# A change to a kernel

A Trainium2 kernel in raw Bass. Each change is traced through the code before it is run; then its result is given, and at the end why.

## The inputs

From the reference program:

~~~python
kernel_name = 'mk_flamingo_gated_d1_seqx_r4_f5d297'
~~~

The reference program's inputs, by name, type and shape:

~~~text
x: float32 [4, 512, 512]
ctx_512: float32 [4, 512, 128]
g_xattn: float32 [1]
g_ffn: float32 [1]
L0_xattn_W: float32 [1, 256]
L0_xattn_b: float32 [1]
L0_ffn_w1: float32 [1408, 512]
L0_ffn_w2: float32 [1408, 512]
L0_ffn_w3: float32 [512, 1408]
~~~

## The kernel

This version passes the check below. Lines that stand in the diff are not repeated here, as marked.

~~~python
from contextlib import ExitStack
import concourse.bass as bass
from concourse import mybir
ALU = mybir.AluOpType
ACT = mybir.ActivationFunctionType
F32 = mybir.dt.float32
F16 = mybir.dt.float16
AX_X = mybir.AxisListType.X
P = 128
BANK = 512
LN_EPS = 1e-5
RMS_EPS = 1e-6
QUANT_EPS = 1e-5
# ... lines 14 to 19 stand in the diff
    DC = ctx_in.shape[2]
    H = w1.shape[0]
    T = B * N // P
    TB = N // P
    KD = D // P
    KH = H // P
    CHUNKS = [(c, min(c + BANK, H)) for c in range(0, H, BANK)]
    NC = len(CHUNKS)
    WCOUNT = float(H * D)
    x_t = x.rearrange("b (t p) d -> (b t) p d", p=P)
    out_t = out.rearrange("b (t p) d -> (b t) p d", p=P)
    ctx_t = ctx_in.rearrange("b (t p) d -> b p t d", p=P)
    w_t = [w1.rearrange("(t p) d -> p t d", p=P), w2.rearrange("(t p) d -> p t d", p=P),
           w3.rearrange("(t p) h -> p t h", p=P)]
    W_ROWS = [KH, KH, KD]
    PIECES = [[(0, 3), (3, 6), (6, 9), (9, 11)], [(0, 3), (3, 6), (6, 9), (9, 11)],
              [(0, 1), (1, 2), (2, 3), (3, 4)]]
    NP = 4
    GROUPS = [(j, min(j + 2, KH)) for j in range(0, KH, 2)]
    NG = len(GROUPS)
    HALVES = [(0, 8), (8, KH)]
    es = ExitStack()
    with es:
        def sb(name, shape, dt=F32):
            return es.enter_context(nc.sbuf_tensor(name, shape, dt))
        def sem(name):
            return es.enter_context(nc.semaphore(name))
# ... lines 47 to 61 stand in the diff
        th_ring = sb("th_ring", [P, 2, D])
        x1_all = sb("x1_all", [P, T, D])
        xn_ring = sb("xn_ring", [P, 4, D])
        xqT = sb("xqT", [P, 4, KD, P], F16)
        raw_room = sb("raw_room", [P, KH * D])
        raw2 = sb("raw2", [P, KH * D])
        raw3 = sb("raw3", [P, KH * D])
        h_ring = raw_room[:, 0:3 * H].rearrange("p (s h) -> p s h", s=3)
        hqT = raw_room[:, 3 * H:4 * H].bitcast(F16).rearrange("p (s k t) -> p s k t", s=2, k=KH)
        raw = [raw_room[:, :].rearrange("p (t d) -> p t d", d=D), raw2[:, :].rearrange("p (t d) -> p t d", d=D),
               raw3[:, :].rearrange("p (t h) -> p t h", h=H)]
        raw_low = [raw_room[:, :].bitcast(F16).rearrange("p (t d u) -> p t d u", d=D, u=2)[:, :, :, 0],
                   raw2[:, :].bitcast(F16).rearrange("p (t d u) -> p t d u", d=D, u=2)[:, :, :, 0],
                   raw3[:, :].bitcast(F16).rearrange("p (t h u) -> p t h u", h=H, u=2)[:, :, :, 0]]
# ... lines 76 to 120 stand in the diff
        w_in = [[sem(f"w_in{w}_{i}") for i in range(NP)] for w in range(3)]
        consts = sem("consts")
        gates_th = sem("gates_th")
        smalls_v = sem("smalls_v")
        smalls_p = sem("smalls_p")
        wj_ready = sem("wj_ready")
        t_ready = sem("t_ready")
        ctxT_ps = sem("ctxT_ps")
        ctxT_sb = sem("ctxT_sb")
        sj_ps = sem("sj_ps")
        sj_sb = sem("sj_sb")
        si_ps = sem("si_ps")
        si_sb = sem("si_sb")
# ... lines 134 to 159 stand in the diff
        out_done = sem("out_done")
        out_st = [sem(f"out_st{i}") for i in range(2)]
        block = es.enter_context(nc.Block())
        @block.sync
        def _(sp):
            def load_x(i):
                if i >= 4:
                    sp.wait_ge(x1_done, i - 3)
                sp.dma_start(x_ring[:, i % 4, :], x_t[i]).then_inc(x_in[i % 4], 16)
# ... lines 169 to 191 stand in the diff
                if t >= 2:
                    sp.wait_ge(out_done, t - 1)
                    sp.dma_start(out_t[t - 2], out_ring[:, t % 2, :]).then_inc(out_st[t % 2], 16)
            for s in range(2):
                sp.wait_ge(out_st[s], 16 * (T // 2))
        @block.gpsimd
        def _(pool):
            g = nc.gpsimd
            chain = [0]
            def link(ins):
# ... lines 202 to 288 stand in the diff
                for n, (lo, hi) in enumerate(GROUPS):
                    k = w * NG + n
                    act.wait_ge(wT_ps, k + 1)
                    m = hi - lo
                    if w < 2:
                        dst = wT[w][:, :, lo * P:hi * P]
                        src = ps_tr16[k % 2][:, 0:m * KD * P].rearrange("p (k c) -> p k c", k=KD)
                    else:
                        dst = wT[2][:, lo:hi, :]
                        src = ps_tr16[k % 2][:, 0:m * D].rearrange("p (k c) -> p k c", k=m)
                    s.activation(dst, src, ACT.Copy, bias=-OFFSET).then_inc(wT_sb, 1)
# ... lines 300 to 311 stand in the diff
                act.wait_ge(xT_ps, i + 1)
                s.activation(xqT[:, i % 4, :, :], ps_x16[:, 0:D].rearrange("p (k c) -> p k c", k=KD), ACT.Copy,
                             bias=-OFFSET).then_inc(xT_sb, 1)
            def silu(i, c):
# ... lines 316 to 327 stand in the diff
                    act.wait_ge(h_sq_done, t - 1)
                else:
                    act.wait_ge(w_abs_done, 3 * NP)
                s.activation(junk[:, t % 2, 0:H], h_ring[:, t % 3, :], ACT.Square,
                             accum_out=h_sq[:, t:t + 1]).then_inc(h_sq_done, 1)
            def evac_h(t):
                for m, (lo, hi) in enumerate(HALVES):
                    act.wait_ge(hT_ps, 2 * t + m + 1)
                    if m == 0 and t >= 2:
                        act.wait_ge(y_ps, t - 1)
# ... lines 338 to 377 stand in the diff
            v = nc.vector
            chain = [0]
            def link(ins):
# ... lines 381 to 530 stand in the diff
            def transpose_w(w):
                for n, (lo, hi) in enumerate(GROUPS):
# ... lines 533 to 539 stand in the diff
                    else:
                        blocks = [(t, j) for j in range(lo, hi) for t in range(KD)]
                    for t, d in blocks:
                        last = m.transpose(ps_tr16[k % 2][:, at:at + P], raw_low[w][:, t, d * P:(d + 1) * P], ident16[:, :])
                        at += P
                    last.then_inc(wT_ps, 1)
            xn_low = xn_ring[:, :, :].bitcast(F16).rearrange("p s (d u) -> p s d u", u=2)[:, :, :, 0]
            h_low = raw_room[:, 0:3 * H].bitcast(F16).rearrange("p (s h u) -> p s h u", s=3, u=2)[:, :, :, 0]
            def transpose_x(i):
                if i >= 1:
                    pe.wait_ge(xT_sb, i)
                pe.wait_ge(xq_done, i + 1)
                for k in range(KD):
                    last = m.transpose(ps_x16[:, k * P:(k + 1) * P], xn_low[:, i % 4, k * P:(k + 1) * P], ident16[:, :])
                last.then_inc(xT_ps, 1)
            def product(i, c, w, bank, free, done):
                n = NC * i + c
                lo, hi = CHUNKS[c]
                if n >= 2:
                    pe.wait_ge(free, n - 1)
                for k in range(KD):
                    last = m.matmul(bank[n % 2][:, 0:hi - lo], xqT[:, i % 4, k, :], wT[w][:, k, lo:hi],
                                    start=(k == 0), stop=(k == KD - 1))
                last.then_inc(done, 1)
            def gate_product(i, c):
                if c == 0:
                    pe.wait_ge(xT_sb, i + 1)
                product(i, c, 0, ps_gate, silu_done, gate_ps)
            def up_product(i, c):
                product(i, c, 1, ps_up, h_done, up_ps)
            def transpose_h(t):
                pe.wait_ge(hq_done, t + 1)
                for n, (lo, hi) in enumerate(HALVES):
                    if t >= 1:
                        pe.wait_ge(hT_sb, 2 * t - 1 + n)
                    for k in range(lo, hi):
                        last = m.transpose(ps_tr16[n][:, (k - lo) * P:(k - lo + 1) * P],
                                           h_low[:, t % 3, k * P:(k + 1) * P], ident16[:, :])
                    last.then_inc(hT_ps, 1)
            def last_product(t):
                if t >= 1:
                    pe.wait_ge(out_done, t)
                for k in range(KH):
                    if k in (0, 8):
# ... lines 584 to 612 stand in the diff
_INS = ['x', 'ctx_512', 'g_xattn', 'g_ffn', 'L0_xattn_W', 'L0_xattn_b', 'L0_ffn_w1', 'L0_ffn_w2', 'L0_ffn_w3']
_OUTS = [((4, 512, 512), 'float32')]
def kernel(**inputs):
    import numpy as _np
    import concourse.bacc as _bacc
    from concourse import mybir as _mybir
    from concourse.bass_utils import run_bass_kernel_spmd as _run
    nc = _bacc.Bacc("TRN2", target_bir_lowering=False, num_devices=1)
    arrays, args = {}, []
    for name in _INS:
        a = _np.ascontiguousarray(inputs[name])
        arrays[f"in_{name}_dram"] = a
        args.append(nc.dram_tensor(f"in_{name}_dram", a.shape, _mybir.dt.from_np(a.dtype), kind="ExternalInput").ap())
    for i, (shape, dtype) in enumerate(_OUTS):
        dt = _mybir.dt.from_np(_np.dtype(dtype))
        args.append(nc.dram_tensor(f"out_{i}_dram", shape, dt, kind="ExternalOutput").ap())
    flamingo_gated_ffn(nc, *args)
    r = _run(nc, [arrays], core_ids=[0])
    return r.results[0]["out_0_dram"]
~~~

## The check

Each version is built for the chip and then run in the instruction-level simulator with its race detector on. The run must end, and the outputs must be finite and agree with the reference within bounds. A version can fail by a data race, a semaphore race, a deadlock, NaN or inf, wrong values, a read of memory that it has not written, or a refusal by the build. The simulator fills memory that was never written with NaN and refuses most reads of bytes that still belong to an earlier tile. The race detector takes semaphore waits and drains, with what follows from them, as order. Queue order serves between TensorE's matmuls and transposes, except in the row-tile case below; on another engine it does not order a compute instruction's write after an earlier compute instruction's read, whatever the distance. It also counts as data races, when nothing orders them, two engines on one PSUM bank and 32-partition quadrant, reads included; two matmuls from different row tiles of one tiling mode into one bank and quadrant; and two Pool instructions in which different Q7 cores both read or both write the same 16 partitions, the cores being counted from each operand's start partition. A wait on an engine's compute instruction covers its earlier compute instructions. Most reads of SBUF or PSUM bytes last written under another tensor's name are refused, padding included.

## Change 1, to the kernel above

~~~diff
--- before.py
+++ after.py
@@ -14,6 +14,7 @@
 QMAX = 127.0
 OFFSET = 1536.0
 ROUND = float(2 ** 23 + 0x406600)
+PRE = 3
 AHEAD = 3
 def flamingo_gated_ffn(nc, x, ctx_in, g_xattn, g_ffn, W, b, w1, w2, w3, out):
     B, N, D = x.shape
@@ -47,15 +48,14 @@
         ident16 = sb("ident16", [P, P], F16)
         ident32 = sb("ident32", [P, P])
         ones = sb("ones", [P, P])
-        minus_half = sb("minus_half", [P, 2])
-        minus_one = sb("minus_one", [P, 1])
+        minus_half = sb("minus_half", [P, 1])
         w_cols = sb("w_cols", [P, 2])
         wj_wide = sb("wj_wide", [P, P])
         b_col = sb("b_col", [P, 1])
         g_cols = sb("g_cols", [P, 2])
         t_cols = sb("t_cols", [P, 2])
         t03 = sb("t03", [P, 1])
-        t04 = sb("t04", [P, 1])
+        t04 = sb("t04", [P, 2])
         sj_wide = sb("sj_wide", [P, B, N])
         si_half = sb("si_half", [P, T])
         x_ring = sb("x_ring", [P, 4, D])
@@ -76,45 +76,47 @@
         wT = [sb("w1T", [P, KD, H], F16), sb("w2T", [P, KD, H], F16), sb("w3T", [P, KH, D], F16)]
         g_ring = sb("g_ring", [P, 4 * H])
         gate = g_ring[:, :].rearrange("p (s h) -> p s h", s=4)
-        ctx_sb = g_ring[:, 0:T * DC].rearrange("p (t d) -> p t d", d=DC)
-        ctxT = g_ring[:, T * DC:T * DC + B * N].rearrange("p (b n) -> p b n", b=B)
+        ctx_sb = raw3[:, 0:T * DC].rearrange("p (t d) -> p t d", d=DC)
+        ctxT = raw3[:, T * DC:T * DC + B * N].rearrange("p (b n) -> p b n", b=B)
         junk = sb("junk", [P, 2, 3 * D], F16)
+        junk_x = sb("junk_x", [P, 2, D], F16)
         out_ring = sb("out_ring", [P, 2, D])
-        bn = sb("bn", [P, 2, T, 6])
+        bn = sb("bn", [P, T, 6])
         ln1 = sb("ln1", [P, T, 2])
-        ln2 = sb("ln2", [P, T, 2])
-        p_a = sb("p_a", [P, T])
-        p_u = sb("p_u", [P, T])
+        ln1_ve = sb("ln1_ve", [P, T])
+        ln1_r = sb("ln1_r", [P, T])
+        ln1_nu = sb("ln1_nu", [P, T])
         slope = sb("slope", [P, T])
         icept = sb("icept", [P, T])
-        p_m = sb("p_m", [P, T])
-        p_v = sb("p_v", [P, T])
+        x1_sum = sb("x1_sum", [P, T])
+        x1_sq = sb("x1_sq", [P, T])
+        x1_ve = sb("x1_ve", [P, T])
         rnorm = sb("rnorm", [P, T])
         neg_mean = sb("neg_mean", [P, T])
         x_max = sb("x_max", [P, T])
-        x_lim = sb("x_lim", [P, T])
-        x_rec = sb("x_rec", [P, T])
+        x_step = sb("x_step", [P, T])
         x_scale = sb("x_scale", [P, T])
-        gate_deq = sb("gate_deq", [P, T])
-        up_deq = sb("up_deq", [P, T])
+        deq = sb("deq", [P, T, 2])
         h_sq = sb("h_sq", [P, T])
         h_max = sb("h_max", [P, T])
         h_ms = sb("h_ms", [P, T])
         h_r = sb("h_r", [P, T])
-        h_lim = sb("h_lim", [P, T])
-        h_rec = sb("h_rec", [P, T])
+        h_floor = sb("h_floor", [P, T])
+        h_step = sb("h_step", [P, T])
         h_scale = sb("h_scale", [P, T])
+        h_norm_step = sb("h_norm_step", [P, T])
         h_deq = sb("h_deq", [P, T])
         w_abs = sb("w_abs", [P, 3, NP])
         w_tot = sb("w_tot", [P, 3])
-        w_inv = sb("w_inv", [P, 3])
-        w_ninv = sb("w_ninv", [P, 3])
+        w_step = sb("w_step", [P, 3])
+        w_neg = sb("w_neg", [P, 3])
         w_scale = sb("w_scale", [P, 3])
-        w_deq = sb("w_deq", [P, 3])
+        w3_deq = sb("w3_deq", [P, 1])
         ps = [es.enter_context(nc.psum_tensor(f"ps{i}", [P, BANK], F32)) for i in range(8)]
         ps_gate, ps_up, ps_tr, ps_x, ps_y = ps[0:2], ps[2:4], ps[4:6], ps[6], ps[7]
         ps_tr16 = [t[:, :].bitcast(F16) for t in ps_tr]
         ps_x16 = ps_x[:, :].bitcast(F16)
+        w_cols_in = sem("w_cols_in")
         small_in = sem("small_in")
         ctx_ld = [sem(f"ctx_ld{i}") for i in range(B)]
         x_in = [sem(f"x_in{i}") for i in range(4)]
@@ -134,26 +136,31 @@
         w_abs_done = sem("w_abs_done")
         w_sum_ps = sem("w_sum_ps")
         w_scaled = sem("w_scaled")
-        w_q = [sem(f"w_q{w}") for w in range(3)]
+        w_clip = sem("w_clip")
+        w_q = sem("w_q")
         wT_ps = sem("wT_ps")
         wT_sb = sem("wT_sb")
         stats1 = sem("stats1")
-        affine = sem("affine")
+        affine_done = sem("affine_done")
+        slopes = sem("slopes")
         tanh_done = sem("tanh_done")
         x1_done = sem("x1_done")
-        stats2 = sem("stats2")
+        x1_sq_done = sem("x1_sq_done")
         xn_done = sem("xn_done")
+        x_scaled = sem("x_scaled")
         xq_done = sem("xq_done")
         xT_ps = sem("xT_ps")
         xT_sb = sem("xT_sb")
-        gate_scale = sem("gate_scale")
+        deq_done = sem("deq_done")
         gate_ps = sem("gate_ps")
         silu_done = sem("silu_done")
         up_ps = sem("up_ps")
         h_done = sem("h_done")
         h_sq_done = sem("h_sq_done")
-        h_max_done = sem("h_max_done")
+        h_floored = sem("h_floored")
+        h_scaled = sem("h_scaled")
         hq_done = sem("hq_done")
+        h_deq_done = sem("h_deq_done")
         hT_ps = sem("hT_ps")
         hT_sb = sem("hT_sb")
         y_ps = sem("y_ps")
@@ -169,23 +176,29 @@
             def load_w(w):
                 for k, (lo, hi) in enumerate(PIECES[w]):
                     sp.dma_start(raw[w][:, lo:hi, :], w_t[w][:, lo:hi, :]).then_inc(w_in[w][k], 16)
+            def load_ctx(n):
+                sp.dma_start(ctx_sb[:, n * TB:(n + 1) * TB, :], ctx_t[n]).then_inc(ctx_ld[n], 16)
             w_halves = W.rearrange("o (a d) -> a d o", a=2)
-            sp.dma_start(w_cols[:, 0:1], w_halves[0]).then_inc(small_in, 16)
-            sp.dma_start(w_cols[:, 1:2], w_halves[1]).then_inc(small_in, 16)
-            sp.dma_start(b_col[:, :], b.rearrange("(o a) -> o a", o=1).broadcast_to([P, 1])).then_inc(small_in, 16)
+            sp.dma_start(w_cols[:, 0:1], w_halves[0]).then_inc(w_cols_in, 16)
+            sp.dma_start(w_cols[:, 1:2], w_halves[1]).then_inc(w_cols_in, 16)
+            load_ctx(0)
             sp.dma_start(g_cols[:, 0:1], g_xattn.rearrange("(o a) -> o a", o=1).broadcast_to([P, 1])).then_inc(small_in, 16)
             sp.dma_start(g_cols[:, 1:2], g_ffn.rearrange("(o a) -> o a", o=1).broadcast_to([P, 1])).then_inc(small_in, 16)
-            for n in range(B):
-                sp.dma_start(ctx_sb[:, n * TB:(n + 1) * TB, :], ctx_t[n]).then_inc(ctx_ld[n], 16)
+            sp.dma_start(b_col[:, :], b.rearrange("(o a) -> o a", o=1).broadcast_to([P, 1])).then_inc(small_in, 16)
             load_x(0)
             load_x(1)
             load_w(0)
             load_x(2)
             load_x(3)
+            for n in range(1, B):
+                load_ctx(n)
             load_w(1)
+            load_x(4)
+            load_x(5)
+            sp.wait_ge(si_ps, 2)
             load_w(2)
-            for i in range(4, 8):
-                load_x(i)
+            load_x(6)
+            load_x(7)
             for t in range(T + 2):
                 if t + 8 < T:
                     load_x(t + 8)
@@ -202,87 +215,105 @@
                 chain[0] += 1
                 ins.then_inc(smalls_p, 1)
                 pool.wait_ge(smalls_p, chain[0])
+            g.memset(ones[:, :], 1.0).then_inc(consts, 1)
+            link(g.memset(ident32[:, :], 0.0))
+            g.affine_select(out=ident32[:, :], in_=ident32[:, :], compare_op=ALU.not_equal, fill=1.0,
+                            base=0, pattern=[[-1, P]], channel_multiplier=1).then_inc(consts, 1)
             link(g.memset(ident16[:, :], 0.0))
-            link(g.memset(ident32[:, :], 0.0))
             g.affine_select(out=ident16[:, :], in_=ident16[:, :], compare_op=ALU.not_equal, fill=1.0,
                             base=0, pattern=[[-1, P]], channel_multiplier=1).then_inc(consts, 1)
-            g.affine_select(out=ident32[:, :], in_=ident32[:, :], compare_op=ALU.not_equal, fill=1.0,
-                            base=0, pattern=[[-1, P]], channel_multiplier=1).then_inc(consts, 1)
-            g.memset(ones[:, :], 1.0).then_inc(consts, 1)
             link(g.memset(minus_half[:, :], -0.5))
-            link(g.memset(minus_one[:, :], -1.0))
-            def normalise_x(i):
-                pool.wait_ge(stats1, i + 2)
+            def slope_x(i):
+                c = slice(i, i + 1)
+                pool.wait_ge(stats1, i + 1)
+                link(g.tensor_scalar(ln1_ve[:, c], ln1[:, c, 1], LN_EPS, None, ALU.add))
+                link(g.tensor_tensor(ln1_r[:, c], ln1_ve[:, c], minus_half[:, :], ALU.pow))
                 if i == 0:
                     pool.wait_ge(t_ready, 1)
-                c = slice(i, i + 2)
-                link(g.tensor_scalar(p_a[:, c], ln1[:, c, 1], LN_EPS, None, ALU.add))
-                link(g.tensor_tensor(p_v[:, c], p_a[:, c], minus_half[:, 0:2], ALU.pow))
-                link(g.tensor_scalar(p_u[:, c], p_v[:, c], t04[:, 0:1], None, ALU.mult))
-                link(g.tensor_scalar(slope[:, c], p_u[:, c], 1.0, None, ALU.add))
-                link(g.tensor_tensor(p_m[:, c], ln1[:, c, 0], p_u[:, c], ALU.mult))
-                link(g.tensor_scalar(icept[:, c], p_m[:, c], -1.0, t03[:, 0:1], ALU.mult, ALU.add))
-                for k in (i, i + 1):
-                    xs = x_ring[:, k % 4, :]
-                    g.tensor_scalar(xs, xs, slope[:, k:k + 1], icept[:, k:k + 1], ALU.mult, ALU.add).then_inc(affine, 1)
+                link(g.tensor_scalar(ln1_nu[:, c], ln1_r[:, c], t04[:, 1:2], None, ALU.mult))
+                g.tensor_scalar(slope[:, c], ln1_r[:, c], t04[:, 0:1], 1.0, ALU.mult, ALU.add).then_inc(slopes, 1)
+                g.tensor_scalar(icept[:, c], ln1[:, c, 0], ln1_nu[:, c], t03[:, 0:1], ALU.mult,
+                                ALU.add).then_inc(slopes, 1)
             def normalise_x1(i):
-                pool.wait_ge(stats2, i + 2)
-                c = slice(i, i + 2)
-                link(g.tensor_scalar(p_a[:, c], ln2[:, c, 1], 1.0 + RMS_EPS, RMS_EPS * LN_EPS, ALU.mult, ALU.add))
-                link(g.tensor_tensor(rnorm[:, c], p_a[:, c], minus_half[:, 0:2], ALU.pow))
-                link(g.tensor_scalar(neg_mean[:, c], ln2[:, c, 0], -1.0, None, ALU.mult))
+                c = slice(i, i + 1)
+                pool.wait_ge(x1_done, i + 1)
+                g.tensor_scalar(neg_mean[:, c], x1_sum[:, c], -1.0 / D, None, ALU.mult)
+                pool.wait_ge(x1_sq_done, i + 1)
+                link(g.tensor_scalar(x1_ve[:, c], x1_sq[:, c], (1.0 + RMS_EPS) / D ** 3, RMS_EPS * LN_EPS, ALU.mult, ALU.add))
+                link(g.tensor_tensor(rnorm[:, c], x1_ve[:, c], minus_half[:, :], ALU.pow))
                 if i >= 4:
-                    pool.wait_ge(xT_ps, i - 2)
-                for k in (i, i + 1):
-                    g.tensor_scalar(xn_ring[:, k % 4, :], x1_all[:, k, :], neg_mean[:, k:k + 1], rnorm[:, k:k + 1],
-                                    ALU.add, ALU.mult).then_inc(xn_done, 1)
-            def quantise_w(w):
-                pool.wait_ge(w_scaled, w + 1)
-                for lo, hi in PIECES[w]:
-                    v = raw[w][:, lo:hi, :]
-                    link(g.tensor_scalar(v, v, w_inv[:, w:w + 1], w_ninv[:, w:w + 1], ALU.min, ALU.max))
-                    g.tensor_scalar(v, v, w_scale[:, w:w + 1], ROUND, ALU.mult, ALU.add).then_inc(w_q[w], 1)
-            def quantise_h(t):
+                    pool.wait_ge(xT_ps, i - 3)
+                g.tensor_scalar(xn_ring[:, i % 4, :], x1_all[:, i, :], neg_mean[:, c], rnorm[:, c],
+                                ALU.add, ALU.mult).then_inc(xn_done, 1)
+            def round_x(i):
+                pool.wait_ge(x_scaled, i + 1)
+                xs = xn_ring[:, i % 4, :]
+                g.tensor_scalar(xs, xs, x_scale[:, i:i + 1], ROUND, ALU.mult, ALU.add).then_inc(xq_done, 1)
+            def round_w(w):
+                for n, (lo, hi) in enumerate(GROUPS if w < 2 else PIECES[w]):
+                    pool.wait_ge(w_clip, w * NG + n + 1)
+                    r = raw[w][:, lo:hi, :]
+                    g.tensor_scalar(r, r, w_scale[:, w:w + 1], ROUND, ALU.mult, ALU.add).then_inc(w_q, 1)
+            def floor_h(t):
                 c = slice(t, t + 1)
                 pool.wait_ge(h_sq_done, t + 1)
                 link(g.tensor_scalar(h_ms[:, c], h_sq[:, c], 1.0 / H, RMS_EPS, ALU.mult, ALU.add))
-                link(g.tensor_tensor(h_r[:, c], h_ms[:, c], minus_half[:, 0:1], ALU.pow))
-                pool.wait_ge(h_max_done, t + 1)
-                link(g.tensor_scalar(h_lim[:, c], h_max[:, c], h_r[:, c], QUANT_EPS, ALU.mult, ALU.max))
-                link(g.tensor_tensor(h_rec[:, c], h_lim[:, c], minus_one[:, 0:1], ALU.pow))
-                link(g.tensor_scalar(h_scale[:, c], h_rec[:, c], h_r[:, c], QMAX, ALU.mult, ALU.mult))
+                link(g.tensor_tensor(h_r[:, c], h_ms[:, c], minus_half[:, :], ALU.pow))
+                g.tensor_scalar(h_floor[:, c], h_ms[:, c], h_r[:, c], QUANT_EPS / QMAX, ALU.mult,
+                                ALU.mult).then_inc(h_floored, 1)
+            def round_h(t):
+                c = slice(t, t + 1)
+                pool.wait_ge(h_scaled, t + 1)
+                r = h_ring[:, t % 3, :]
+                g.tensor_scalar(r, r, h_scale[:, c], ROUND, ALU.mult, ALU.add).then_inc(hq_done, 1)
                 if t == 0:
                     pool.wait_ge(w_scaled, 3)
-                link(g.tensor_scalar(h_deq[:, c], h_lim[:, c], w_deq[:, 2:3], None, ALU.mult))
-                v = h_ring[:, t % 3, :]
-                g.tensor_scalar(v, v, h_scale[:, c], ROUND, ALU.mult, ALU.add).then_inc(hq_done, 1)
-            for i in (0, 2):
-                normalise_x(i)
-            for i in (0, 2):
+                g.tensor_scalar(h_deq[:, c], h_step[:, c], h_r[:, c], w3_deq[:, 0:1], ALU.mult,
+                                ALU.mult).then_inc(h_deq_done, 1)
+            for i in (0, 1):
+                slope_x(i)
+            for i in (0, 1):
                 normalise_x1(i)
-            normalise_x(4)
-            quantise_w(2)
+            for i in (0, 1):
+                round_x(i)
+            round_w(0)
+            for i in (2, 3):
+                slope_x(i)
+            for i in (2, 3):
+                normalise_x1(i)
+            for i in (2, 3):
+                round_x(i)
+            slope_x(4)
+            round_w(1)
             normalise_x1(4)
-            for t in range(T):
-                if t % 2 == 0 and t + 6 < T:
-                    normalise_x(t + 6)
+            slope_x(5)
+            round_w(2)
+            for t in range(T + 1):
                 if t >= 1:
-                    quantise_h(t - 1)
-                if t % 2 == 1 and t + 5 < T:
+                    round_h(t - 1)
+                if t + 4 < T:
+                    round_x(t + 4)
+                if t + 5 < T:
                     normalise_x1(t + 5)
-            quantise_h(T - 1)
+                if t + 6 < T:
+                    slope_x(t + 6)
+                if t < T:
+                    floor_h(t)
         @block.scalar
         def _(act):
             s = nc.scalar
-            act.wait_ge(small_in, 80)
-            s.activation(t_cols[:, :], g_cols[:, :], ACT.Tanh).then_inc(gates_th, 1)
+            def evac_ctx(n):
+                act.wait_ge(ctxT_ps, n + 1)
+                s.activation(ctxT[:, n, :], ps_up[0][:, :], ACT.Copy).then_inc(ctxT_sb, 1)
+                act.wait_ge(sj_ps, n + 1)
+                s.activation(sj_wide[:, n, :], ps_up[1][:, :], ACT.Copy).then_inc(sj_sb, 1)
             def sum_w(w):
                 for k, (lo, hi) in enumerate(PIECES[w]):
-                    act.wait_ge(w_in[w][k], 16)
-                    v = raw[w][:, lo:hi, :]
                     n = w * NP + k
                     if n >= 2:
                         act.wait_ge(w_abs_done, n - 1)
+                    act.wait_ge(w_in[w][k], 16)
+                    v = raw[w][:, lo:hi, :]
                     j = junk[:, n % 2, 0:(hi - lo) * v.shape[2]].rearrange("p (t d) -> p t d", t=hi - lo)
                     s.activation(j, v, ACT.Abs, accum_out=w_abs[:, w, k:k + 1]).then_inc(w_abs_done, 1)
             def evac_w(w):
@@ -300,12 +331,22 @@
             def score(i):
                 if i >= 2:
                     act.wait_ge(x1_done, i - 1)
-                if i == 0:
-                    act.wait_ge(si_sb, 1)
                 if i % TB == 0:
                     act.wait_ge(sj_sb, i // TB + 1)
+                if i == 0 or i == TB:
+                    act.wait_ge(si_sb, i // TB + 1)
                 s.activation(th_ring[:, i % 2, :], sj_wide[:, i // TB, :], ACT.Tanh, bias=si_half[:, i:i + 1],
                              scale=0.5).then_inc(tanh_done, 1)
+            def affine_x(i):
+                act.wait_ge(slopes, 2 * i + 2)
+                xs = x_ring[:, i % 4, :]
+                s.activation(xs, xs, ACT.Identity, bias=icept[:, i:i + 1], scale=slope[:, i:i + 1]).then_inc(affine_done, 1)
+            def deviations(i):
+                act.wait_ge(x1_done, i + 1)
+                if i >= 2:
+                    act.wait_ge(x1_sq_done, i - 1)
+                s.activation(junk_x[:, i % 2, :], x1_all[:, i, :], ACT.Square, bias=x1_sum[:, i:i + 1],
+                             scale=-float(D), accum_out=x1_sq[:, i:i + 1]).then_inc(x1_sq_done, 1)
             def evac_x(i):
                 if i >= 4:
                     act.wait_ge(up_ps, NC * (i - 3))
@@ -316,12 +357,12 @@
                 n = NC * i + c
                 lo, hi = CHUNKS[c]
                 if c == 0:
-                    act.wait_ge(gate_scale, i + 1)
+                    act.wait_ge(deq_done, min(i + 1, PRE) if i < PRE else i + 2)
                 if i >= 4:
                     act.wait_ge(h_done, n - 4 * NC + 1)
                 act.wait_ge(gate_ps, n + 1)
                 s.activation(gate[:, i % 4, lo:hi], ps_gate[n % 2][:, 0:hi - lo], ACT.Silu,
-                             scale=gate_deq[:, i:i + 1]).then_inc(silu_done, 1)
+                             scale=deq[:, i, 0:1]).then_inc(silu_done, 1)
             def square(t):
                 act.wait_ge(h_done, NC * (t + 1))
                 if t >= 2:
@@ -338,40 +379,66 @@
                     s.activation(hqT[:, t % 2, lo:hi, :],
                                  ps_tr16[m][:, 0:(hi - lo) * P].rearrange("p (k c) -> p k c", k=hi - lo), ACT.Copy,
                                  bias=-OFFSET).then_inc(hT_sb, 1)
-            for n in range(B):
-                act.wait_ge(ctxT_ps, n + 1)
-                s.activation(ctxT[:, n, :], ps_tr[n % 2][:, :], ACT.Copy).then_inc(ctxT_sb, 1)
-            for n in range(B):
-                act.wait_ge(sj_ps, n + 1)
-                s.activation(sj_wide[:, n, :], ps_gate[n % 2][:, :], ACT.Copy).then_inc(sj_sb, 1)
+            act.wait_ge(consts, 1)
+            s.activation(junk_x[:, 1, 0:1], ones[:, 0:1], ACT.Silu).then_inc(gates_th, 1)
+            act.wait_ge(small_in, 48)
+            act.wait_ge(gates_th, 1)
+            s.activation(t_cols[:, :], g_cols[:, :], ACT.Tanh).then_inc(gates_th, 1)
+            evac_ctx(0)
             score(0)
             score(1)
+            affine_x(0)
+            affine_x(1)
+            deviations(0)
+            deviations(1)
             sum_w(0)
+            evac_x(0)
+            evac_x(1)
             score(2)
             score(3)
-            for i in range(4):
-                evac_x(i)
             evac_w(0)
+            affine_x(2)
+            affine_x(3)
+            for c in range(NC):
+                silu(0, c)
+            deviations(2)
+            deviations(3)
+            for c in range(NC):
+                silu(1, c)
             sum_w(1)
-            for i in range(AHEAD):
-                for c in range(NC):
-                    silu(i, c)
+            evac_ctx(1)
+            evac_ctx(2)
+            evac_ctx(3)
+            evac_x(2)
+            evac_x(3)
+            for c in range(NC):
+                silu(2, c)
             score(4)
+            affine_x(4)
             evac_w(1)
+            deviations(4)
+            sum_w(2)
             score(5)
-            sum_w(2)
-            evac_w(2)
             for t in range(T):
-                for c in range(NC):
-                    if t + AHEAD < T:
-                        silu(t + AHEAD, c)
+                if t + 5 < T:
+                    affine_x(t + 5)
+                if t + AHEAD < T:
+                    silu(t + AHEAD, 0)
+                if t + 5 < T:
+                    deviations(t + 5)
+                if t + AHEAD < T:
+                    silu(t + AHEAD, 1)
                 if t + 4 < T:
                     evac_x(t + 4)
                 if t >= 1:
                     evac_h(t - 1)
+                if t + AHEAD < T:
+                    silu(t + AHEAD, 2)
                 square(t)
                 if t + 6 < T:
                     score(t + 6)
+                if t == 0:
+                    evac_w(2)
             evac_h(T - 1)
         @block.vector
         def _(dve):
@@ -381,150 +448,148 @@
                 chain[0] += 1
                 ins.then_inc(smalls_v, 1)
                 dve.wait_ge(smalls_v, chain[0])
-            def moments(src, dst, part, done):
-                link(v.bn_stats(part, src))
-                v.bn_aggr(dst, part).then_inc(done, 1)
             def stats_x(i):
                 dve.wait_ge(x_in[i % 4], 16 * (i // 4 + 1))
-                moments(x_ring[:, i % 4, :], ln1[:, i, :], bn[:, 0, i, :], stats1)
+                link(v.bn_stats(bn[:, i, :], x_ring[:, i % 4, :]))
+                v.bn_aggr(ln1[:, i, :], bn[:, i, :]).then_inc(stats1, 1)
             def make_x1(i):
-                dve.wait_ge(affine, i + 1)
+                dve.wait_ge(affine_done, i + 1)
                 dve.wait_ge(tanh_done, i + 1)
-                ins = v.scalar_tensor_tensor(out=x1_all[:, i, :], in0=th_ring[:, i % 2, :], scalar=t03[:, 0:1],
-                                             in1=x_ring[:, i % 4, :], op0=ALU.mult, op1=ALU.add)
-                ins.then_inc(x1_done, 1)
-                dve.wait_ge(x1_done, i + 1)
-                moments(x1_all[:, i, :], ln2[:, i, :], bn[:, 1, i, :], stats2)
-            def quantise_x(i):
-                for k in (i, i + 1):
-                    dve.wait_ge(xn_done, k + 1)
-                    ins = v.tensor_reduce(out=x_max[:, k:k + 1], in_=xn_ring[:, k % 4, :], axis=AX_X, op=ALU.max,
-                                          apply_absolute_value=True)
-                link(ins)
-                c = slice(i, i + 2)
-                link(v.tensor_scalar(x_lim[:, c], x_max[:, c], QUANT_EPS, None, ALU.max))
-                link(v.reciprocal(x_rec[:, c], x_lim[:, c]))
-                link(v.tensor_scalar(x_scale[:, c], x_rec[:, c], QMAX, None, ALU.mult))
-                for k in (i, i + 1):
-                    xs = xn_ring[:, k % 4, :]
-                    v.tensor_scalar(xs, xs, x_scale[:, k:k + 1], ROUND, ALU.mult, ALU.add).then_inc(xq_done, 1)
+                v.scalar_tensor_tensor(out=x1_all[:, i, :], in0=th_ring[:, i % 2, :], scalar=t03[:, 0:1],
+                                       in1=x_ring[:, i % 4, :], op0=ALU.mult, op1=ALU.add,
+                                       accum_out=x1_sum[:, i:i + 1]).then_inc(x1_done, 1)
+            def scale_x(i):
+                c = slice(i, i + 1)
+                dve.wait_ge(xn_done, i + 1)
+                link(v.tensor_reduce(out=x_max[:, c], in_=xn_ring[:, i % 4, :], axis=AX_X, op=ALU.max,
+                                     apply_absolute_value=True))
+                link(v.tensor_scalar(x_step[:, c], x_max[:, c], 1.0 / QMAX, QUANT_EPS / QMAX, ALU.mult, ALU.max))
+                v.reciprocal(x_scale[:, c], x_step[:, c]).then_inc(x_scaled, 1)
             def scale_w(w):
                 dve.wait_ge(w_sum_ps, w + 1)
                 link(v.reduce_sum(w_tot[:, w:w + 1], ps_y[:, w * NP:(w + 1) * NP], AX_X))
-                link(v.tensor_scalar(w_inv[:, w:w + 1], w_tot[:, w:w + 1], 1.0 / WCOUNT, QUANT_EPS, ALU.mult, ALU.max))
-                link(v.reciprocal(w_scale[:, w:w + 1], w_inv[:, w:w + 1]))
+                link(v.tensor_scalar(w_step[:, w:w + 1], w_tot[:, w:w + 1], 1.0 / WCOUNT, QUANT_EPS, ALU.mult, ALU.max))
                 if w == 2:
-                    link(v.tensor_scalar(w_deq[:, 2:3], w_inv[:, 2:3], 1.0 / QMAX, t_cols[:, 1:2], ALU.mult, ALU.mult))
-                else:
-                    link(v.tensor_scalar(w_deq[:, w:w + 1], w_inv[:, w:w + 1], 1.0 / QMAX, None, ALU.mult))
-                v.tensor_scalar(w_ninv[:, w:w + 1], w_inv[:, w:w + 1], -1.0, None, ALU.mult).then_inc(w_scaled, 1)
+                    v.tensor_scalar(w3_deq[:, 0:1], w_step[:, 2:3], t_cols[:, 1:2], None, ALU.mult)
+                v.reciprocal(w_scale[:, w:w + 1], w_step[:, w:w + 1])
+                v.tensor_scalar(w_neg[:, w:w + 1], w_step[:, w:w + 1], -1.0, None, ALU.mult).then_inc(w_scaled, 1)
                 dve.wait_ge(w_scaled, w + 1)
-            def quantise_w(w):
-                for lo, hi in GROUPS:
+            def clip_w(w):
+                for lo, hi in (GROUPS if w < 2 else PIECES[w]):
                     r = raw[w][:, lo:hi, :]
-                    link(v.tensor_scalar(r, r, w_inv[:, w:w + 1], w_ninv[:, w:w + 1], ALU.min, ALU.max))
-                    v.tensor_scalar(r, r, w_scale[:, w:w + 1], ROUND, ALU.mult, ALU.add).then_inc(w_q[w], 1)
-            def scale_gate(i):
-                v.tensor_scalar(gate_deq[:, i:i + 1], x_lim[:, i:i + 1], w_deq[:, 0:1], None,
-                                ALU.mult).then_inc(gate_scale, 1)
-            def scale_up(i):
-                link(v.tensor_scalar(up_deq[:, i:i + 1], x_lim[:, i:i + 1], w_deq[:, 1:2], None, ALU.mult))
+                    v.tensor_scalar(r, r, w_step[:, w:w + 1], w_neg[:, w:w + 1], ALU.min, ALU.max).then_inc(w_clip, 1)
+            def dequant(i, lo, hi):
+                v.tensor_scalar(deq[:, i, lo:hi], w_step[:, lo:hi], x_step[:, i:i + 1], None, ALU.mult).then_inc(deq_done, 1)
             def hidden(t, c):
                 n = NC * t + c
                 lo, hi = CHUNKS[c]
                 if c == 0 and t >= 3:
                     dve.wait_ge(hT_ps, 2 * (t - 2))
+                if c == 0:
+                    dve.wait_ge(deq_done, max(t + 2, PRE + 1))
                 dve.wait_ge(silu_done, n + 1)
                 dve.wait_ge(up_ps, n + 1)
                 v.scalar_tensor_tensor(out=h_ring[:, t % 3, lo:hi], in0=ps_up[n % 2][:, 0:hi - lo],
-                                       scalar=up_deq[:, t:t + 1], in1=gate[:, t % 4, lo:hi], op0=ALU.mult,
+                                       scalar=deq[:, t, 1:2], in1=gate[:, t % 4, lo:hi], op0=ALU.mult,
                                        op1=ALU.mult).then_inc(h_done, 1)
-            def max_h(t):
+            def scale_h(t):
+                c = slice(t, t + 1)
                 dve.wait_ge(h_done, NC * (t + 1))
-                v.tensor_reduce(out=h_max[:, t:t + 1], in_=h_ring[:, t % 3, :], axis=AX_X, op=ALU.max,
-                                apply_absolute_value=True).then_inc(h_max_done, 1)
+                link(v.tensor_reduce(out=h_max[:, c], in_=h_ring[:, t % 3, :], axis=AX_X, op=ALU.max,
+                                     apply_absolute_value=True))
+                dve.wait_ge(h_floored, t + 1)
+                link(v.tensor_scalar(h_step[:, c], h_max[:, c], 1.0 / QMAX, h_floor[:, c], ALU.mult, ALU.max))
+                v.reciprocal(h_scale[:, c], h_step[:, c]).then_inc(h_scaled, 1)
             def finish(t):
                 if t >= 2:
                     dve.wait_ge(out_st[t % 2], 16 * (t // 2))
-                if t == 0:
-                    dve.wait_ge(hq_done, 1)
+                dve.wait_ge(h_deq_done, t + 1)
                 dve.wait_ge(y_ps, t + 1)
                 v.scalar_tensor_tensor(out=out_ring[:, t % 2, :], in0=ps_y[:, :], scalar=h_deq[:, t:t + 1],
                                        in1=x1_all[:, t, :], op0=ALU.mult, op1=ALU.add).then_inc(out_done, 1)
-            dve.wait_ge(consts, 3)
-            dve.wait_ge(small_in, 80)
+            dve.wait_ge(consts, 1)
+            dve.wait_ge(w_cols_in, 32)
             v.tensor_scalar(wj_wide[:, :], ones[:, :], w_cols[:, 1:2], None, ALU.mult).then_inc(wj_ready, 1)
-            dve.wait_ge(gates_th, 1)
-            link(v.tensor_scalar(t03[:, :], t_cols[:, 0:1], 0.3, None, ALU.mult))
-            v.tensor_scalar(t04[:, :], t_cols[:, 0:1], 0.4, None, ALU.mult).then_inc(t_ready, 1)
+            dve.wait_ge(gates_th, 2)
+            v.tensor_scalar(t03[:, :], t_cols[:, 0:1], 0.3, None, ALU.mult)
+            v.tensor_scalar(t04[:, 0:1], t_cols[:, 0:1], 0.4, None, ALU.mult)
+            v.tensor_scalar(t04[:, 1:2], t_cols[:, 0:1], -0.4, None, ALU.mult).then_inc(t_ready, 1)
+            dve.wait_ge(t_ready, 1)
             stats_x(0)
             stats_x(1)
             dve.wait_ge(si_ps, 1)
-            v.tensor_scalar(si_half[:, :], ps_y[:, 64:64 + T], b_col[:, 0:1], 0.5, ALU.add, ALU.mult).then_inc(si_sb, 1)
+            v.tensor_scalar(si_half[:, 0:TB], ps_y[:, 64:64 + TB], b_col[:, 0:1], 0.5, ALU.add, ALU.mult).then_inc(si_sb, 1)
             make_x1(0)
             make_x1(1)
+            scale_x(0)
+            scale_x(1)
+            scale_w(0)
+            clip_w(0)
             stats_x(2)
             stats_x(3)
-            quantise_x(0)
+            dve.wait_ge(x_scaled, 2)
+            dequant(0, 0, 1)
+            dequant(1, 0, 1)
             make_x1(2)
             make_x1(3)
-            quantise_x(2)
-            scale_w(0)
-            quantise_w(0)
-            for i in range(AHEAD):
-                scale_gate(i)
+            dve.wait_ge(si_ps, 2)
+            v.tensor_scalar(si_half[:, TB:T], ps_y[:, 64 + TB:64 + T], b_col[:, 0:1], 0.5, ALU.add,
+                            ALU.mult).then_inc(si_sb, 1)
+            scale_x(2)
+            scale_x(3)
+            dve.wait_ge(x_scaled, 4)
+            dequant(2, 0, 1)
             stats_x(4)
+            scale_w(1)
+            clip_w(1)
+            v.tensor_scalar(deq[:, 0:PRE, 1], x_step[:, 0:PRE], w_step[:, 1:2], None, ALU.mult).then_inc(deq_done, 1)
+            dequant(3, 0, 2)
+            make_x1(4)
             stats_x(5)
-            scale_w(1)
-            quantise_w(1)
-            make_x1(4)
-            make_x1(5)
+            scale_x(4)
+            dve.wait_ge(x_scaled, 5)
+            dequant(4, 0, 2)
             scale_w(2)
+            clip_w(2)
             for t in range(T):
-                if t + AHEAD < T:
-                    scale_gate(t + AHEAD)
-                scale_up(t)
-                hidden(t, 0)
                 if t >= 2:
                     finish(t - 2)
+                if t + 5 < T:
+                    make_x1(t + 5)
+                hidden(t, 0)
+                if t + 6 < T:
+                    stats_x(t + 6)
                 hidden(t, 1)
-                if t % 2 == 0 and t + 6 < T:
-                    stats_x(t + 6)
-                    stats_x(t + 7)
+                if t + 5 < T:
+                    scale_x(t + 5)
                 hidden(t, 2)
-                max_h(t)
-                if t % 2 == 0 and t + 4 < T:
-                    quantise_x(t + 4)
-                if t + 6 < T:
-                    make_x1(t + 6)
+                if t + 5 < T:
+                    dequant(t + 5, 0, 2)
+                scale_h(t)
             finish(T - 2)
             finish(T - 1)
         @block.tensor
         def _(pe):
             m = nc.tensor
-            pe.wait_ge(consts, 3)
-            for n in range(B):
+            def cross_scores(n):
                 pe.wait_ge(ctx_ld[n], 16)
-                if n >= 2:
-                    pe.wait_ge(ctxT_sb, n - 1)
+                if n >= 1:
+                    pe.wait_ge(ctxT_sb, n)
                 for k in range(TB):
-                    last = m.transpose(ps_tr[n % 2][:, k * P:(k + 1) * P], ctx_sb[:, n * TB + k, :], ident32[:, :])
+                    last = m.transpose(ps_up[0][:, k * P:(k + 1) * P], ctx_sb[:, n * TB + k, :], ident32[:, :])
                 last.then_inc(ctxT_ps, 1)
-            pe.wait_ge(wj_ready, 1)
-            for n in range(B):
                 pe.wait_ge(ctxT_sb, n + 1)
-                if n >= 2:
-                    pe.wait_ge(sj_sb, n - 1)
-                m.matmul(ps_gate[n % 2][:, :], wj_wide[:, :], ctxT[:, n, :], start=True, stop=True).then_inc(sj_ps, 1)
-            for i in range(T):
-                last = m.matmul(ps_y[:, 64 + i:65 + i], ctxT[:, i // TB, (i % TB) * P:(i % TB + 1) * P],
-                                w_cols[:, 0:1], start=True, stop=True)
-            last.then_inc(si_ps, 1)
+                if n >= 1:
+                    pe.wait_ge(sj_sb, n)
+                m.matmul(ps_up[1][:, :], wj_wide[:, :], ctxT[:, n, :], start=True, stop=True).then_inc(sj_ps, 1)
+                for i in range(n * TB, (n + 1) * TB):
+                    last = m.matmul(ps_y[:, 64 + i:65 + i], ctxT[:, n, (i % TB) * P:(i % TB + 1) * P],
+                                    w_cols[:, 0:1], start=True, stop=True)
+                return last
             def sum_w(w):
                 pe.wait_ge(w_abs_done, NP * (w + 1))
-                if w == 0:
-                    pe.wait_ge(si_sb, 1)
-                else:
+                pe.wait_ge(si_sb, min(w + 1, 2))
+                if w >= 1:
                     pe.wait_ge(w_scaled, w)
                 m.matmul(ps_y[:, w * NP:(w + 1) * NP], ones[:, :], w_abs[:, w, :], start=True,
                          stop=True).then_inc(w_sum_ps, 1)
@@ -533,7 +598,7 @@
                     k = w * NG + n
                     if k >= 2:
                         pe.wait_ge(wT_sb, k - 1)
-                    pe.wait_ge(w_q[w], n + 1 if w < 2 else NP)
+                    pe.wait_ge(w_q, k + 1 if w < 2 else 2 * NG + NP)
                     at = 0
                     if w < 2:
                         blocks = [(t, d) for d in range(KD) for t in range(lo, hi)]
@@ -584,29 +649,44 @@
                         pe.wait_ge(hT_sb, 2 * t + 1 + k // 8)
                     last = m.matmul(ps_y[:, :], hqT[:, t % 2, k, :], wT[2][:, k, :], start=(k == 0), stop=(k == KH - 1))
                 last.then_inc(y_ps, 1)
-            for i in range(4):
-                transpose_x(i)
+            pe.wait_ge(consts, 3)
+            pe.wait_ge(wj_ready, 1)
+            cross_scores(0).then_inc(si_ps, 1)
+            transpose_x(0)
+            transpose_x(1)
             sum_w(0)
             transpose_w(0)
             pe.wait_ge(wT_sb, NG)
-            for i in range(AHEAD):
+            for i in (0, 1):
                 for c in range(NC):
                     gate_product(i, c)
+            pe.wait_ge(w_scaled, 1)
+            for n in range(1, B):
+                last = cross_scores(n)
+            last.then_inc(si_ps, 1)
+            transpose_x(2)
+            transpose_x(3)
+            for c in range(NC):
+                gate_product(2, c)
             sum_w(1)
             transpose_w(1)
             sum_w(2)
-            transpose_w(2)
-            pe.wait_ge(wT_sb, 3 * NG)
-            pe.wait_ge(w_scaled, 3)
+            pe.wait_ge(wT_sb, 2 * NG)
             for t in range(T):
                 for c in range(NC):
+                    if c == 2:
+                        if t + 4 < T:
+                            transpose_x(t + 4)
+                        if t >= 1:
+                            transpose_h(t - 1)
                     if t + AHEAD < T:
                         gate_product(t + AHEAD, c)
                     up_product(t, c)
-                if t + 4 < T:
-                    transpose_x(t + 4)
-                if t >= 1:
-                    transpose_h(t - 1)
+                if t == 0:
+                    pe.wait_ge(w_scaled, 3)
+                    transpose_w(2)
+                    pe.wait_ge(wT_sb, 3 * NG)
+                else:
                     last_product(t - 1)
             transpose_h(T - 1)
             last_product(T - 1)
~~~

### Trace

1. Hunks in order.
- `PRE = 3`. `minus_half` becomes [P,1], `minus_one` goes, `t04` becomes [P,2].
- `ctx_sb` and `ctxT` move from `g_ring` to `raw3`. `junk_x` (fp16) and many small columns are new.
- Semaphores: `w_cols_in`, `w_clip`, one `w_q`, `affine_done`, `slopes`, `x1_sq_done`, `x_scaled`, `deq_done`, `h_floored`, `h_scaled`, `h_deq_done`.
- Sync: ctx loads are split, and `load_w(2)` sits behind `si_ps` 2.
- Pool: constants reordered; `slope_x`, `normalise_x1`, `round_x`, `round_w`, `floor_h`, `round_h`.
- ACT: `evac_ctx`, `affine_x`, `deviations`, a new order.
- Vector: x1 gets `accum_out`; `scale_x`, `clip_w`, `dequant`, `scale_h`.
- Tensor: `cross_scores` on `ps_up[0:2]` and `ps_y`; new loop order, with `transpose_w(2)` inside t=0.

2. Shapes. T=16, TB=4, D=512, KD=4, H=1408, KH=11, NC=3, NG=6. With DC=128 (the transposes need it), `ctx_sb` is 2048 floats and `ctxT` another 2048; 4096 fits in the 5632 of `raw3`. Both are views of `raw3`, so no foreign tensor name arises. SBUF growth is mainly the 2048 bytes of `junk_x`; the large tensors come to about 203,500 bytes and the small ones to perhaps 2 KB, under 208 KiB by more than 5 KiB.

3. Can the w3 load overwrite live ctx data? `sp.wait_ge(si_ps, 2)` stands before `load_w(2)`. The second `si_ps` increment is on the last score matmul of n=3. By then PE has waited on every `ctx_ld` and on `ctxT_sb` 4, so ctx DMAs, ACT writes and PE reads are all before it. That wait closes it.

4. Constants. Pool issues the `ones` memset (consts 1), then `link(...)` waits on a later Pool instruction before `ident32` adds the second. `act.wait_ge(consts, 1)` can therefore be met only by `ones`. `small_in` has three DMAs and is waited at 48; `w_cols_in` has two and is waited at 32. `b_col` reaches Vector through `gates_th` 2. The warm-up Silu into `junk_x[:, 1, 0:1]` is before `deviations(1)` by ACT's own `gates_th` wait.

5. PSUM banks in the prologue. `ps_up[0]` is rewritten after `ctxT_sb >= n`, `ps_up[1]` after `sj_sb >= n`. Who protects `up_product(0, 1)` from ACT's last read of `ps_up[1]`? PE waits `wT_sb, 2 * NG`, and ACT runs `evac_w(1)` after `evac_ctx(3)`, so the last increment covers that read.
For `ps_y`: `sum_w(0)` waits `si_sb` 1; `cross_scores(1)` waits `w_scaled` 1; `sum_w(1)` waits `si_sb` 2; `sum_w(2)` waits `w_scaled` 2; `last_product(0)` follows `w_scaled` 3. No two engines meet in the bank.

6. Counts. `w_clip`: 6, 12, 16; Pool waits `w * NG + n + 1`, at most 16. `w_q`: PE waits k+1 up to 12, then 16. `slopes`: two per tile, waited at 2i+2, and the next tile's pair comes only after links. `deq_done`: tiles 0,1,2 give 3, the up column for three tiles gives 4, tile 3 gives 5, tile 4 gives 6. `silu(2)` waits 3, `silu(3)` 5, `silu(4)` 6; `hidden(0)` waits 4, `hidden(3)` 5. All agree.

7. Prologue waits for a cycle. `transpose_x(1)` needs `xT_sb` 1, from `evac_x(0)`, behind ACT's `sum_w(0)`, which needs only DMAs. Then PE `sum_w(0)`, Vector `scale_w(0)`, `clip_w(0)`, Pool `round_w(0)`, PE transposes, `evac_w(0)`. `affine_x(2)` needs `slope_x(2)`, which needs `stats_x(2)`, after `clip_w(0)` with no PE wait. `silu(1)` follows `deviations(3)`, which needs `make_x1(3)`, issued before Vector's `si_ps` 2 wait. `evac_ctx(1)` pairs with `cross_scores(1)`, after `gate_product(1)`, whose Silus precede it. `affine_x(4)` is before `evac_w(1)` and `make_x1(4)` after `clip_w(1)`: no loop.

8. Main loop. At t=0, `evac_x(4)` needs `up_ps` 3. PE's `up_product(0, 2)` is behind `transpose_x(4)` (`xq_done` 5, Pool's first loop action) and `gate_product(3, 2)` (`silu_done` 10, from `silu(3, 0)` earlier on ACT), and needs `h_done` 1. `scale_x(5)` needs `deviations(5)`, issued before `evac_x(4)`. `scale_h(0)` needs `floor_h(0)`, after `square(0)`, needing `hidden(0, 2)`, already issued. `evac_w(2)` pairs with PE's `transpose_w(2)`.
At t=7: `finish(5)` needs `y_ps` 6 from PE's t=6 turn; `make_x1(12)` needs `affine_x(12)`, from `slope_x(12)` in Pool's t=6 turn. At the end Pool's t=16 turn does `round_h(15)`, and PE finishes `transpose_h(15)` and `last_product(15)`. No cycle.

9. Ring reuse. `xn_ring` slot 0 is rewritten by `normalise_x1(4)` after `xT_ps` 1. `h_ring` slot 0 at t=3 waits `hT_ps` 2. In-place `round_h` over ACT's `square` read: `h_scaled` follows Vector's `h_floored` wait, which follows Pool's `h_sq_done` wait. `x_ring` in place on ACT: `slopes` follows `stats1`. Reload waits `x1_done`. `raw_room` becoming `h_ring`: Vector's `up_ps` 1 follows the w1 transposes.

10. Read-after-write on one engine. The Trainium skill's VectorE page says the `DRAIN` after every op does not make this safe, so each needs a wait or an explicit drain. `w_step` is linked before its readers, `x_step` before `reciprocal`, and `t03` is covered by the `t_ready` wait. On Pool `neg_mean` is unlinked, but later links cover it. `h_ms` and `h_r` are linked.

11. Arithmetic. Square of (sum − D·x1) summed is D³·var, and `(1.0 + RMS_EPS) / D ** 3` with `RMS_EPS * LN_EPS` gives the old expression. Slope 1+0.4·t·r and intercept 0.3·t−mean·0.4·t·r match. h: step = max(hmax/127, sqrt(ms)·eps/127), and h_step·h_r·w_step·t equals the old factor.

12. Is anything non-finite on the way? `deviations` writes its elementwise result to fp16 `junk_x`. A deviation of 1 gives 512² = 262144, above fp16's 65504, so these bytes may be inf. `accum_out` goes to fp32 `x1_sq`, and the Trainium skill's activation-table page says the fp32 results are added. No line reads `junk_x`. Whether an unread inf is objected to, or saturates, is not shown by any printed line; the stated demand is on the outputs.

13. Operands: Pool touches no PSUM; pointer scalars are [P,1]; the `accum_out` of `scalar_tensor_tensor` is taken as the sum, as `neg_mean` expects.

14. Weighing. Counts, rings, banks and waits close. The riskiest new access is the w3 load over `ctx_sb` and `ctxT`, closed by `sp.wait_ge(si_ps, 2)`. What remains is the fp16 overflow in unread `junk_x`, which would show as inf on the way. The forecast is a pass, with that as the main doubt.

Verdict before the run: it passes the check (chance of passing: 69 in 100).

### Result

The version passed the check.

## Why change 1 passed

A near version failed with a data race:

~~~text
RaceCondition: Single-core race (core 0)
WRITE(g_ring) without proper synchronization with prior op WRITE(g_ring) that updates ctx_ld1 to 16, but this WRITE only waited on ctx_ld1 >= 0. The prior op is SDMA packets on HWDGE queue of SP (qSPDynamicHW) engines 0,1,2,3,4,5,6,7,8,9,10,11,12,13,14,15 (#14 on engine 0).
Prior Instruction I-66 :  SP DMACopy out=[dt.float32@g_ring_set+512:[[5632, 128], [128, 4], [1, 128]]] in=[dt.float32@in_ctx_512_dram_set+65536:[[128, 128], [16384, 4], [1, 128]]] queue=qSPDynamicHW mode=Copy oob_is_err=True cce_op=AluOpType.bypass single_packet=False ant_dge_precooked=True  update:S[ctx_ld1]+=16
[cut]
~~~

From that version to this one:

~~~diff
--- before.py
+++ after.py
@@ -77,6 +77,6 @@
         g_ring = sb("g_ring", [P, 4 * H])
         gate = g_ring[:, :].rearrange("p (s h) -> p s h", s=4)
-        ctx_sb = g_ring[:, 0:T * DC].rearrange("p (t d) -> p t d", d=DC)
-        ctxT = g_ring[:, T * DC:T * DC + B * N].rearrange("p (b n) -> p b n", b=B)
+        ctx_sb = raw3[:, 0:T * DC].rearrange("p (t d) -> p t d", d=DC)
+        ctxT = raw3[:, T * DC:T * DC + B * N].rearrange("p (b n) -> p b n", b=B)
         junk = sb("junk", [P, 2, 3 * D], F16)
         junk_x = sb("junk_x", [P, 2, D], F16)
@@ -196,4 +196,5 @@
             load_x(4)
             load_x(5)
+            sp.wait_ge(si_ps, 2)
             load_w(2)
             load_x(6)
@@ -532,4 +533,7 @@
             make_x1(2)
             make_x1(3)
+            dve.wait_ge(si_ps, 2)
+            v.tensor_scalar(si_half[:, TB:T], ps_y[:, 64 + TB:64 + T], b_col[:, 0:1], 0.5, ALU.add,
+                            ALU.mult).then_inc(si_sb, 1)
             scale_x(2)
             scale_x(3)
@@ -541,7 +545,4 @@
             v.tensor_scalar(deq[:, 0:PRE, 1], x_step[:, 0:PRE], w_step[:, 1:2], None, ALU.mult).then_inc(deq_done, 1)
             dequant(3, 0, 2)
-            dve.wait_ge(si_ps, 2)
-            v.tensor_scalar(si_half[:, TB:T], ps_y[:, 64 + TB:64 + T], b_col[:, 0:1], 0.5, ALU.add,
-                            ALU.mult).then_inc(si_sb, 1)
             make_x1(4)
             stats_x(5)
~~~

The easiest break was the space shared by the late context loads and early Silu results. `silu(0, c)` and `silu(1, c)` now run before `evac_ctx(1)`. In the near version `ctx_sb` lay in `g_ring`, and the message's DMA writes columns 512 to 1023 there. Its cut second write is likely `silu(0, 1)`, which covers `gate[:, 0, 512:1024]` and has no wait that follows `ctx_ld1`. The rule comes from the message: a compute instruction's write over bytes that an earlier DMA on SP's queue writes needs a wait between them.

Here `ctx_sb = raw3[:, 0:T * DC]` and `ctxT` behind it take those bytes out of Silu's way. The w3 load then becomes the competing writer. `sp.wait_ge(si_ps, 2)` before `load_w(2)` holds it until the last score matmul. PE reaches that matmul only after all four `ctx_ld` waits and `ctxT_sb` 4, so the context DMAs, the ACT copies and the PE reads all come first.

The moved `si_half` write matters too. PE's `sum_w(1)` waits for `si_sb` 2. In the near version Vector raised `si_sb` to 2 only after `scale_w(1)`, which itself waits for that matmul. By the printed lines that is a deadlock (not run, since the race stopped it first). Here the write stands ahead of `scale_w(1)`.

On a chip. No chip run of this version is shown, and a pass in the simulator leaves that open.

The trace in hindsight. Step 3 decided it, by closing the w3 load over live context data with the `si_ps` wait. It did not say why the buffers had left `g_ring`.

Step 7 is false at "which needs only DMAs": ACT's `sum_w(0)` also waits `w_abs_done, n - 1`, for 1 and 2 at n = 2 and 3. Those are its own earlier increments, so no cycle follows.

Step 7 also never tested the `si_sb` 2 wait of `sum_w(1)` against Vector's order, the cycle the near version contained; step 5 used that wait only for the bank.

The result settles step 12's doubt for this checker: any overflow in the unread fp16 `junk_x` drew no objection. No step rested on left-out lines for its verdict.

To carry over. When loads are delayed past the start of compute, check every buffer that shares their space for a writer that now comes first, and check that the new home's next writer waits for their last reader. When a wait count is raised, check that its increment does not stand behind the waiter's own result.
